# Pacing of the routing-list scatter on the GpSimd queue in the shared-expert stage

A Trainium2 kernel in raw Bass, reviewed for correctness before it was run.

## The reference

~~~python
import numpy as np
import jax
import jax.numpy as jnp
def _softmax(x, axis=-1):
    return jax.nn.softmax(x, axis=axis)
def _gelu(x):
    return jax.nn.gelu(x, approximate=True)
def _silu(x):
    return jax.nn.silu(x)
def _sigmoid(x):
    return jax.nn.sigmoid(x)
def _layernorm(x, axis=-1, eps=1e-05):
    m = jnp.mean(x, axis=axis, keepdims=True)
    v = jnp.var(x, axis=axis, keepdims=True)
    return (x - m) / jnp.sqrt(v + eps)
def _scatter_add(tgt, idx, src, axis=0):
    return tgt.at[idx].add(src)
def _segment_sum(src, seg, n):
    return jax.ops.segment_sum(src, seg, n)
kernel_name = 'mk_xattn_ffn_d2_seqx_r2_1b20c8'
def setup_inputs(seed: int=0):
    np.random.seed(seed)
    _w = jnp.asarray
    def _rec_inputs():
        import jax
        import jax.numpy as jnp
        _rk = jax.random.key(seed)
        x = -0.0003929 + 0.9999 * jax.random.normal(jax.random.fold_in(_rk, 1), (8, 512, 512), jnp.float32)
        _lenS = 512 - jax.random.randint(jax.random.fold_in(_rk, 7), (8,), 0, max(1, 512 // 4) + 1, jnp.int32)
        _lenS2 = 120 - jax.random.randint(jax.random.fold_in(_rk, 8), (8,), 0, max(1, 120 // 4) + 1, jnp.int32)
        _ctx_1024P = jax.random.normal(jax.random.fold_in(_rk, 11), (8, 16, 512), jnp.float32)
        _ctx_1024c = jax.random.dirichlet(jax.random.fold_in(_rk, 511), 0.3 * jnp.ones((16,), jnp.float32), (8, 120))
        _ctx_1024t = jnp.einsum('bsk,bkd->bsd', _ctx_1024c, _ctx_1024P)
        _ctx_1024t = _ctx_1024t * jax.lax.rsqrt(jnp.mean(jnp.square(_ctx_1024t)) + 1e-12) * 0.953939
        ctx_1024 = 2.81802e-05 + 1.00001 * (_ctx_1024t + 0.3 * jax.random.normal(jax.random.fold_in(_rk, 611), (8, 120, 512), jnp.float32))
        return (x, ctx_1024)
    x, ctx_1024 = _rec_inputs()
    def _L0_xattn_setup():
        import jax, jax.numpy as jnp
        import numpy as np
        EMBED = 512
        B, I, J = (8, 1024, 1024)
        SCALE = EMBED ** (-0.5)
        key = jax.random.key(seed)
        ks = jax.random.split(key, 5)
        s = EMBED ** (-0.5)
        return {'q_in': jax.random.normal(ks[0], (B, I, EMBED), dtype=jnp.float32), 'k_v': jax.random.normal(ks[1], (B, J, EMBED), dtype=jnp.float32), 'Wq': jax.random.normal(ks[2], (EMBED, EMBED), dtype=jnp.float32) * s, 'bq': jnp.zeros((EMBED,), dtype=jnp.float32), 'Wk': jax.random.normal(ks[3], (EMBED, EMBED), dtype=jnp.float32) * s, 'bk': jnp.zeros((EMBED,), dtype=jnp.float32), 'Wv': jax.random.normal(ks[4], (EMBED, EMBED), dtype=jnp.float32) * s, 'bv': jnp.zeros((EMBED,), dtype=jnp.float32)}
    _L0_xattn_all = _L0_xattn_setup()
    _L0_xattn_in = {k: v for k, v in _L0_xattn_all.items() if k in ('Wq', 'bq', 'Wk', 'bk', 'Wv', 'bv')}
    del _L0_xattn_all
    def _L0_ffn_setup():
        import jax, jax.numpy as jnp
        import numpy as np
        INT8_MAX = 127.0
        def _absmax_scale(x, axes):
            amax = jnp.max(jnp.abs(x), axis=axes, keepdims=True)
            return jnp.maximum(amax, 1e-12) / INT8_MAX
        key = jax.random.key(seed)
        k1, k2 = jax.random.split(key)
        lhs = jax.random.normal(k1, (4, 4096, 512), dtype=jnp.float32)
        rhs = jax.random.normal(k2, (512, 512), dtype=jnp.float32)
        return {'lhs': lhs, 'rhs': rhs}
    _L0_ffn_all = _L0_ffn_setup()
    _L0_ffn_in = {k: v for k, v in _L0_ffn_all.items() if k in ('rhs',)}
    del _L0_ffn_all
    def _L1_xattn_setup():
        import jax, jax.numpy as jnp
        import numpy as np
        D_MODEL = 512
        N_HEADS = 16
        HEAD_DIM = D_MODEL // N_HEADS
        key = jax.random.key(seed)
        k1, k2, k3, k4, k5, k6 = jax.random.split(key, 6)
        B, T_q, T_kv = (4, 512, 2048)
        s = 1.0 / np.sqrt(D_MODEL)
        return {'query': jax.random.normal(k1, (B, T_q, D_MODEL), dtype=jnp.float32), 'kv_source': jax.random.normal(k2, (B, T_kv, D_MODEL), dtype=jnp.float32), 'w_q': jax.random.normal(k3, (D_MODEL, D_MODEL), dtype=jnp.float32) * s, 'w_k': jax.random.normal(k4, (D_MODEL, D_MODEL), dtype=jnp.float32) * s, 'w_v': jax.random.normal(k5, (D_MODEL, D_MODEL), dtype=jnp.float32) * s, 'w_o': jax.random.normal(k6, (D_MODEL, D_MODEL), dtype=jnp.float32) * s}
    _L1_xattn_all = _L1_xattn_setup()
    _L1_xattn_in = {k: v for k, v in _L1_xattn_all.items() if k in ('w_q', 'w_k', 'w_v', 'w_o')}
    del _L1_xattn_all
    def _L1_ffn_setup():
        import jax, jax.numpy as jnp
        import numpy as np
        B, S, H = (2, 1024, 512)
        E_DYN, E_FIX = (8, 1)
        I_DYN, I_FIX = (256, 1024)
        TOP_K = 4
        TOP_P = 0.75
        JITTER_EPS = 0.1
        CAPACITY_FACTOR = 1.25
        MIN_CAPACITY = 4
        def _sparse_mixer(scores):
            T = scores.shape[0]
            rows = jnp.arange(T)
            masked_scores = scores
            mults, sels = ([], [])
            for _ in range(TOP_K):
                thr = jnp.max(masked_scores, axis=-1, keepdims=True)
                sel = jnp.argmax(masked_scores, axis=-1)
                factor = jnp.maximum(jnp.abs(scores), jnp.abs(thr))
                jmask = (thr - scores) / factor > 2.0 * JITTER_EPS
                gates = jax.nn.softmax(jnp.where(jmask, -jnp.inf, masked_scores), axis=-1)
                mult = jnp.take_along_axis(gates, sel[:, None], axis=-1)[:, 0]
                masked_scores = masked_scores.at[rows, sel].set(-jnp.inf)
                mults.append(mult)
                sels.append(sel)
            return (jnp.stack(mults, axis=-1), jnp.stack(sels, axis=-1))
        key = jax.random.key(seed)
        k = jax.random.split(key, 8)
        sc = 0.02
        return {'hidden_states': jax.random.normal(k[0], (B, S, H), jnp.float32), 'gate_w': jax.random.normal(k[1], (E_DYN + E_FIX, H), jnp.float32) * sc, 'dyn_gate_w': jax.random.normal(k[2], (E_DYN, I_DYN, H), jnp.float32) * sc, 'dyn_up_w': jax.random.normal(k[3], (E_DYN, I_DYN, H), jnp.float32) * sc, 'dyn_down_w': jax.random.normal(k[4], (E_DYN, H, I_DYN), jnp.float32) * sc, 'sh_gate_w': jax.random.normal(k[5], (E_FIX, I_FIX, H), jnp.float32) * sc, 'sh_up_w': jax.random.normal(k[6], (E_FIX, I_FIX, H), jnp.float32) * sc, 'sh_down_w': jax.random.normal(k[7], (E_FIX, H, I_FIX), jnp.float32) * sc}
    _L1_ffn_all = _L1_ffn_setup()
    _L1_ffn_in = {k: v for k, v in _L1_ffn_all.items() if k in ('gate_w', 'dyn_gate_w', 'dyn_up_w', 'dyn_down_w', 'sh_gate_w', 'sh_up_w', 'sh_down_w')}
    del _L1_ffn_all
    return {'x': x, 'ctx_1024': ctx_1024, 'L0_xattn_Wq': _L0_xattn_in['Wq'], 'L0_xattn_bq': _L0_xattn_in['bq'], 'L0_xattn_Wk': _L0_xattn_in['Wk'], 'L0_xattn_bk': _L0_xattn_in['bk'], 'L0_xattn_Wv': _L0_xattn_in['Wv'], 'L0_xattn_bv': _L0_xattn_in['bv'], 'L0_ffn_rhs': _L0_ffn_in['rhs'], 'L1_xattn_w_q': _L1_xattn_in['w_q'], 'L1_xattn_w_k': _L1_xattn_in['w_k'], 'L1_xattn_w_v': _L1_xattn_in['w_v'], 'L1_xattn_w_o': _L1_xattn_in['w_o'], 'L1_ffn_gate_w': _L1_ffn_in['gate_w'], 'L1_ffn_dyn_gate_w': _L1_ffn_in['dyn_gate_w'], 'L1_ffn_dyn_up_w': _L1_ffn_in['dyn_up_w'], 'L1_ffn_dyn_down_w': _L1_ffn_in['dyn_down_w'], 'L1_ffn_sh_gate_w': _L1_ffn_in['sh_gate_w'], 'L1_ffn_sh_up_w': _L1_ffn_in['sh_up_w'], 'L1_ffn_sh_down_w': _L1_ffn_in['sh_down_w']}
def reference(x, ctx_1024, L0_xattn_Wq, L0_xattn_bq, L0_xattn_Wk, L0_xattn_bk, L0_xattn_Wv, L0_xattn_bv, L0_ffn_rhs, L1_xattn_w_q, L1_xattn_w_k, L1_xattn_w_v, L1_xattn_w_o, L1_ffn_gate_w, L1_ffn_dyn_gate_w, L1_ffn_dyn_up_w, L1_ffn_dyn_down_w, L1_ffn_sh_gate_w, L1_ffn_sh_up_w, L1_ffn_sh_down_w):
    import jax
    import jax.numpy as jnp
    def _L0_xattn_ref(q_in, k_v, Wq, bq, Wk, bk, Wv, bv):
        import jax, jax.numpy as jnp
        import numpy as np
        EMBED = 512
        B, I, J = (8, 1024, 1024)
        SCALE = EMBED ** (-0.5)
        q = q_in @ Wq + bq
        k = k_v @ Wk + bk
        v = k_v @ Wv + bv
        sim = jnp.einsum('bid,bjd->bij', q, k) * SCALE
        attn = jax.nn.softmax(sim, axis=-1)
        out = jnp.einsum('bij,bjd->bid', attn, v)
        return out
    def _L0_ffn_ref(lhs, rhs):
        import jax, jax.numpy as jnp
        import numpy as np
        INT8_MAX = 127.0
        def _absmax_scale(x, axes):
            amax = jnp.max(jnp.abs(x), axis=axes, keepdims=True)
            return jnp.maximum(amax, 1e-12) / INT8_MAX
        lhs_scale = _absmax_scale(lhs, (2,))
        rhs_scale = _absmax_scale(rhs, (0,))
        q_lhs = jnp.clip(jnp.round(lhs / lhs_scale), -INT8_MAX, INT8_MAX).astype(jnp.int8)
        q_rhs = jnp.clip(jnp.round(rhs / rhs_scale), -INT8_MAX, INT8_MAX).astype(jnp.int8)
        acc = jax.lax.dot_general(q_lhs, q_rhs, (((2,), (0,)), ((), ())), preferred_element_type=jnp.int32)
        return acc.astype(jnp.float32) * lhs_scale * rhs_scale
    def _L1_xattn_ref(query, kv_source, w_q, w_k, w_v, w_o):
        import jax, jax.numpy as jnp
        import numpy as np
        D_MODEL = 512
        N_HEADS = 16
        HEAD_DIM = D_MODEL // N_HEADS
        B, T_q, _ = query.shape
        T_kv = kv_source.shape[1]
        q = (query @ w_q.T).reshape(B, T_q, N_HEADS, HEAD_DIM)
        k = (kv_source @ w_k.T).reshape(B, T_kv, N_HEADS, HEAD_DIM)
        v = (kv_source @ w_v.T).reshape(B, T_kv, N_HEADS, HEAD_DIM)
        scale = HEAD_DIM ** (-0.5)
        attn = jax.nn.softmax(jnp.einsum('bqhd,bkhd->bhqk', q, k) * scale, axis=-1)
        out = jnp.einsum('bhqk,bkhd->bqhd', attn, v).reshape(B, T_q, D_MODEL)
        return out @ w_o.T
    def _L1_ffn_ref(hidden_states, gate_w, dyn_gate_w, dyn_up_w, dyn_down_w, sh_gate_w, sh_up_w, sh_down_w):
        import jax, jax.numpy as jnp
        import numpy as np
        B, S, H = (2, 1024, 512)
        E_DYN, E_FIX = (8, 1)
        I_DYN, I_FIX = (256, 1024)
        TOP_K = 4
        TOP_P = 0.75
        JITTER_EPS = 0.1
        CAPACITY_FACTOR = 1.25
        MIN_CAPACITY = 4
        def _sparse_mixer(scores):
            T = scores.shape[0]
            rows = jnp.arange(T)
            masked_scores = scores
            mults, sels = ([], [])
            for _ in range(TOP_K):
                thr = jnp.max(masked_scores, axis=-1, keepdims=True)
                sel = jnp.argmax(masked_scores, axis=-1)
                factor = jnp.maximum(jnp.abs(scores), jnp.abs(thr))
                jmask = (thr - scores) / factor > 2.0 * JITTER_EPS
                gates = jax.nn.softmax(jnp.where(jmask, -jnp.inf, masked_scores), axis=-1)
                mult = jnp.take_along_axis(gates, sel[:, None], axis=-1)[:, 0]
                masked_scores = masked_scores.at[rows, sel].set(-jnp.inf)
                mults.append(mult)
                sels.append(sel)
            return (jnp.stack(mults, axis=-1), jnp.stack(sels, axis=-1))
        Bv, Sv, Hv = hidden_states.shape
        T = Bv * Sv
        x = hidden_states.reshape(T, Hv)
        full_logits = x @ gate_w.T
        dyn_logits = full_logits[:, :E_DYN]
        probs = jax.nn.softmax(dyn_logits, axis=-1)
        sorted_p = jnp.sort(probs, axis=-1)[:, ::-1]
        csum = jnp.cumsum(sorted_p, axis=-1)
        dyn_k = jnp.minimum(jnp.sum(csum < TOP_P, axis=-1) + 1, TOP_K)
        mult, sel = _sparse_mixer(dyn_logits)
        slot_valid = jnp.arange(TOP_K)[None, :] < dyn_k[:, None]
        mult = jnp.where(slot_valid, mult, 0.0)
        rows = jnp.arange(T)
        rw = jnp.zeros((T, E_DYN), x.dtype).at[rows[:, None], sel].add(mult)
        rw = rw / jnp.sum(rw, axis=-1, keepdims=True)
        mask_dyn = (rw > 0).astype(jnp.int32)
        cap = max(int(np.ceil(T / E_DYN * CAPACITY_FACTOR)), MIN_CAPACITY)
        mask_dyn = mask_dyn * (jnp.cumsum(mask_dyn, axis=0) <= cap)
        expert_mask = jnp.concatenate([mask_dyn, jnp.ones((T, E_FIX), jnp.int32)], axis=-1)
        maskf = expert_mask.astype(x.dtype)
        gw = jax.nn.softmax(jnp.where(expert_mask == 0, -jnp.inf, full_logits), axis=-1)
        gd = rw * jnp.sum(gw[:, :E_DYN], axis=-1, keepdims=True)
        global_w = jnp.concatenate([gd, gw[:, E_DYN:]], axis=-1) * maskf
        g = jnp.einsum('th,eih->tei', x, dyn_gate_w)
        u = jnp.einsum('th,eih->tei', x, dyn_up_w)
        y_dyn = jnp.einsum('tei,ehi->teh', jax.nn.silu(g) * u, dyn_down_w)
        out = jnp.einsum('te,teh->th', global_w[:, :E_DYN], y_dyn)
        gs = jnp.einsum('th,fih->tfi', x, sh_gate_w)
        us = jnp.einsum('th,fih->tfi', x, sh_up_w)
        y_sh = jnp.einsum('tfi,fhi->tfh', jax.nn.silu(gs) * us, sh_down_w)
        out = out + jnp.einsum('tf,tfh->th', global_w[:, E_DYN:], y_sh)
        return out.reshape(Bv, Sv, Hv)
    x = x + _L0_xattn_ref(_layernorm(x, axis=-1), ctx_1024, L0_xattn_Wq, L0_xattn_bq, L0_xattn_Wk, L0_xattn_bk, L0_xattn_Wv, L0_xattn_bv)
    x = x + _L0_ffn_ref(_layernorm(x, axis=-1), L0_ffn_rhs)
    x = x + _L1_xattn_ref(_layernorm(x, axis=-1), ctx_1024, L1_xattn_w_q, L1_xattn_w_k, L1_xattn_w_v, L1_xattn_w_o)
    x = x + _L1_ffn_ref(_layernorm(x, axis=-1), L1_ffn_gate_w, L1_ffn_dyn_gate_w, L1_ffn_dyn_up_w, L1_ffn_dyn_down_w, L1_ffn_sh_gate_w, L1_ffn_sh_up_w, L1_ffn_sh_down_w)
    return x
_drawn_inputs = setup_inputs
def setup_inputs(seed=0):
    import zlib
    import numpy as np
    out = dict(_drawn_inputs(seed))
    spreads = {'L0_xattn_bq': (0.0, 0.336), 'L0_xattn_bk': (0.0, 0.8), 'L0_xattn_bv': (0.0, 0.1)}
    factors = {'L1_xattn_w_q': 6.261,
     'L1_xattn_w_k': 6.255,
     'L1_ffn_gate_w': 8.0,
     'L1_ffn_dyn_gate_w': 8.0,
     'L1_ffn_dyn_up_w': 8.0,
     'L1_ffn_dyn_down_w': 8.0,
     'L1_ffn_sh_gate_w': 8.0,
     'L1_ffn_sh_up_w': 8.0,
     'L1_ffn_sh_down_w': 8.0}
    for name, (base, spread) in spreads.items():
        noise = np.random.default_rng([zlib.crc32(name.encode()), seed]).standard_normal(out[name].shape)
        drawn = base * np.exp(spread * noise) if base else spread * noise
        out[name] = jnp.asarray(drawn.astype(out[name].dtype))
    for name, factor in factors.items():
        out[name] = (out[name] * factor).astype(out[name].dtype)
    return out
~~~

## The kernel before

This version passed the check below.

Parts that the change does not touch are left out, as marked.

~~~python
import concourse.bass as bass
from concourse import mybir
from contextlib import ExitStack
f32 = mybir.dt.float32
f16 = mybir.dt.float16
bf16 = mybir.dt.bfloat16
u32 = mybir.dt.uint32
ALU = mybir.AluOpType
ACT = mybir.ActivationFunctionType
AX = mybir.AxisListType
P = 128
B, S, D = 8, 512, 512
J = 120
T = B * S
NT = T // P
TB = S // P
KC = D // P
JB = B * J
HEADS, DH = 16, 32
HC = P // DH
E = 8
IE, IS = 256, 1024
CAP = 640
EPS = 1e-5
WS = 64.0
HS = 1.0 / 16
CT = CAP // P
WN = 2 * KC * IE + IE // P * D
PARTS = [slice(n * WN // 3, (n + 1) * WN // 3) for n in range(3)]
SC0 = float(D) ** -0.5
SC1 = float(DH) ** -0.5
PASSES = ((0, 0), (1, 0), (0, 1))
COPIES = 3
ROUND = 1.5 * 2.0 ** 23
# ... lines 35 to 43 left out
class Scope:
# ... lines 45 to 47 left out
    def sb(self, name, shape, dt=f32):
        return self.ctx.enter_context(self.nc.sbuf_tensor(self.stage + name, shape, dt))
    def ps(self, name, shape, dt=f32):
        return self.ctx.enter_context(self.nc.psum_tensor(self.stage + name, shape, dt))
    def sem(self, name):
        handle = self.nc.alloc_semaphore(self.stage + name)
# ... lines 54 to 103 left out
def front(nc, g, io):
    LEAD, LAG = 8, 7
    NH = JB // 2
    KN = HC * KC * J
    with ExitStack() as ctx:
# ... lines 109 to 193 left out
        NJ = len(jobs)
        REAL = ("v0", "m0", "k1", "v1")
        FIRST = -2
# ... lines 197 to 218 left out
        SPLITS = ["L0_Wv", "L1_wvT", "L1_wkT", "L1_wqT", "L1_woT"]
# ... lines 220 to 843 left out
def attention1(nc, g, io):
    LEAD, LAG = 6, 5
    PLACE = (1, 0, 2, 3)
# ... lines 847 to 1076 left out
                def rows_high(u):
                    if live(u):
                        act.wait_ge(s["xt_mm"], u + 1)
                        need(act, s["q_mm"], u - 1)
                        act.activation(xT[:, u % 2, 0], ps_x[:, :, :], ACT.Copy).then_inc(s["xt_hi"], 1)
                def output_high(u):
                    if live(u):
                        act.wait_ge(s["o_tr"], u + 1)
                        need(act, s["y_mm"], u - 1)
                        act.activation(oT[:, u % 2, 0], ps_x[:, :, :], ACT.Copy).then_inc(s["o_hi"], 1)
                def gate_high(u):
                    if live(u):
                        act.wait_ge(s["g_tr"], u + 1)
                        need(act, s["l_mm"], u - 1)
                        need(act, gt_out[u % 2], 16 * (u // 2))
                        act.activation(gT[:, u % 2, 0], ps_g[:, :, :], ACT.Copy).then_inc(s["g_hi"], 1)
                def step(t):
                    prob_high(t - 1, 0)
                    query_high(t + 1)
                    rows_high(t + 2)
                    prob_high(t - 1, 1)
                    exps(t - 1, 3)
                    prob_high(t - 1, 2)
                    exps(t, 0)
                    exps(t, 1)
                    prob_high(t - 1, 3)
                    output_high(t - 2)
                    gate_high(t - 4)
                    exps(t, 2)
                    if t == NT + 1:
                        for n in range(2):
                            act.wait_ge(g.keys_in[n], 16 * COPIES * B // 2)
                        tokens(act, g, io, 0, 0, xs_in)
                    if t == 1:
                        act.wait_ge(gw_in, 16)
                        act.activation(gws[:, 0], gwf[:, :, :], ACT.Copy, scale=WS).then_inc(gw_hi, 1)
                steps(step)
                act.wait_ge(xs_in, 16 * TB)
            @block.tensor
            def _(pe):
                def scores(u, c):
                    if not live(u):
                        return
                    b = u // TB
                    if c == 0:
                        pe.wait_ge(q_in[u % 2], 16 * COPIES * (u // 2 + 1))
                    if c == 0 and u % TB == 0:
                        pe.wait_ge(g.keys_in[b % 2], 16 * COPIES * (b // 2 + 1))
                    need(pe, c4["exp"], KC * u + c - 1)
                    for h in range(HC):
                        last = pe.matmul(ps_s[c % 2][:, h, :], g.queries[0:3 * DH, u % 2, h, c * P:(c + 1) * P],
                                         g.keys[0:3 * DH, b % 2, h, c * J:(c + 1) * J], start=True, stop=True)
                    last.then_inc(c4["s_mm"], 1)
                def prob_transposed(u, c):
                    if not live(u):
                        return
                    pe.wait_ge(c4["exp"], KC * u + c + 1)
                    need(pe, c4["p_lo"], KC * u + c - 1)
                    for h in range(HC):
                        last = pe.transpose(ps_p[c % 2][0:J, h, :], prob[:, c, h, :], g.ident[:, :])
                    last.then_inc(c4["p_mm"], 1)
                def outputs(u, c):
                    if not live(u):
                        return
                    if c == PLACE.index(0):
                        need(pe, s["of"], u)
                    pe.wait_ge(c4["p_lo"], KC * u + c + 1)
                    for h in range(HC):
                        cols = slice((c * HC + h) * DH, (c * HC + h + 1) * DH)
                        for n, (a, b) in enumerate(((0, 0), (0, 1), (1, 0))):
                            last = pe.matmul(ps_o[:, cols], pT[0:J, c, a, h, :], g.v1[0:J, b, u // TB, cols],
                                             start=n == 0, stop=n == 2)
                    last.then_inc(c4["o_mm"], 1)
                def transposed(to, src):
                    for k in range(KC):
                        last = pe.transpose(to[:, k, :], src[:, k * P:(k + 1) * P], g.ident[:, :])
                    return last
                def rows_transposed(u):
                    if live(u):
                        pe.wait_ge(ln.ok, u + 1)
                        need(pe, s["xt_lo"], u)
                        need(pe, s["o_lo"], u - 4)
                        transposed(ps_x, ln.xn[:, u % 2]).then_inc(s["xt_mm"], 1)
                def queries(u, half):
                    if not live(u):
                        return
                    if half == 0:
                        pe.wait_ge(s["xt_lo"], u + 1)
                        need(pe, s["q_lo"], u)
                    for mm in (2 * half, 2 * half + 1):
                        last = matmuls(pe, ps_q[:, mm, :], lambda a, k: g.wq1[:, a, k, mm * P:(mm + 1) * P],
                                       lambda a, k: xT[:, u % 2, a, k, :])
                    if half == 1:
                        last.then_inc(s["q_mm"], 1)
                def output_transposed(u):
                    if live(u):
                        pe.wait_ge(s["of"], u + 1)
                        need(pe, s["o_lo"], u)
                        need(pe, s["xt_lo"], min(u + 5, NT))
                        need(pe, s["l_ok"], u - 2)
                        transposed(ps_x, of).then_inc(s["o_tr"], 1)
                def product(u, half):
                    if not live(u):
                        return
                    if half == 0:
                        pe.wait_ge(s["o_lo"], u + 1)
                        need(pe, s["x_new"], u)
                        need(pe, s["g_lo"], u - 1)
                    for k in (2 * half, 2 * half + 1):
                        for n, (a, b) in enumerate(PASSES):
                            last = pe.matmul(ps_y[:, :], oT[:, u % 2, a, k, :], g.wo1[:, b, k, :],
                                             start=k == 0 and n == 0, stop=k == KC - 1 and n == 2)
                    if half == 1:
                        last.then_inc(s["y_mm"], 1)
                def gate_transposed(u):
                    if live(u):
                        pe.wait_ge(lg.ok, u + 1)
                        need(pe, s["x_new"], min(u + 2, NT))
                        need(pe, s["g_lo"], u)
                        transposed(ps_g, lg.xn[:, u % 2]).then_inc(s["g_tr"], 1)
                def gate_logits(u):
                    if live(u):
                        pe.wait_ge(s["g_lo"], u + 1)
                        need(pe, s["xt_lo"], min(u + 8, NT))
                        need(pe, s["o_lo"], min(u + 3, NT))
                        need(pe, s["l_ok"], u)
                        pe.wait_ge(gw_lo, 1)
                        matmuls(pe, ps_l, lambda a, k: gT[:, u % 2, a, k, :], lambda a, k: gws[:, a, k, :]).then_inc(s["l_mm"], 1)
                def step(t):
                    outputs(t - 2, 0)
                    outputs(t - 2, 2)
                    prob_transposed(t - 1, 0)
                    scores(t - 1, 3)
                    outputs(t - 2, 3)
                    rows_transposed(t + 2)
                    prob_transposed(t - 1, 1)
                    scores(t, 0)
                    product(t - 3, 0)
                    prob_transposed(t - 1, 2)
                    gate_logits(t - 5)
                    queries(t + 2, 0)
                    scores(t, 1)
                    product(t - 3, 1)
                    prob_transposed(t - 1, 3)
                    outputs(t - 1, 1)
                    output_transposed(t - 2)
                    scores(t, 2)
                    gate_transposed(t - 4)
                    queries(t + 2, 1)
                steps(step)
TOPK = 4
TOP_P = 0.75
JITTER2 = 0.2
BIG = 1e30
OFF = float(1 << 20)
class Route:
    def __init__(self, m, g):
        A = lambda name: m.sb(name, [P, NT, E])
        V = lambda name: m.sb(name, [P, NT, 1])
        sm, alive, absl, rev, eq, pr, diff, fac, ex, keep = (
            A(n) for n in ("sm", "alive", "absl", "rev", "eq", "pr", "diff", "fac", "ex", "keep"))
        oh = [A(f"oh{k}") for k in range(TOPK)]
        rw, sel, pos, kept, wgt, slot = (A(n) for n in ("rw", "sel", "pos", "kept", "wgt", "slot"))
        cum0, cum1 = sm, absl
        thr = [V(f"thr{k}") for k in range(TOPK)]
        mult = [V(f"mult{k}") for k in range(TOPK)]
        mx, athr, z, z8, csum, valid, rsum, sd, sk = (
            V(n) for n in ("mx", "athr", "z", "z8", "csum", "valid", "rsum", "sd", "sk"))
        pk = [V(f"pk{k}") for k in range(1, TOPK)]
        full = m.sb("full", [P, NT, E + 1])
        selb = m.sb("selb", [P, NT, E], bf16)
        tri = m.sb("tri", [P, P], bf16)
        one = m.sb("one", [P, P], bf16)
        erow = m.sb("erow", [P, NT, E], mybir.dt.int32)
        token = m.sb("token", [P, NT, 1], mybir.dt.int32)
        blank = m.sb("blank", [P, E * CAP // P, 2], mybir.dt.int32)
        load = m.sb("load", [P, NT, TOPK, 2], u32)
        index = m.sb("index", [P, NT, TOPK], u32)
        counts = m.sb("counts", [P, 2, NT, E])
        done = m.sem("done")
        consts, exp_in, exp_out, sel_ok, count_mm, counted, lists, blank_out, listed = (
            m.sem(n) for n in ("consts", "exp_in", "exp_out", "sel_ok", "count_mm", "counted", "lists", "blank_out", "listed"))
        wide = lambda v: v[:, :, 0:1].to_broadcast([P, NT, E])
        def constants(pool, io):
            pool.iota(erow[:, :, :], pattern=[[0, NT], [1, E]], base=0, channel_multiplier=0).then_inc(consts, 1)
            pool.iota(token[:, :, :], pattern=[[P, NT], [0, 1]], base=0, channel_multiplier=1).then_inc(consts, 1)
            pool.iota(blank[:, :, 0:1].rearrange("p (e n) c -> p e n c", e=E),
                      pattern=[[0, E], [P, CAP // P], [0, 1]], base=T, channel_multiplier=1).then_inc(consts, 1)
            pool.memset(blank[:, :, 1:2], 0).then_inc(consts, 1)
            pool.memset(one[:, :], 1.0).then_inc(consts, 1)
            pool.wait_ge(consts, 5)
            pool.affine_select(out=tri[:, :], in_=one[:, :], compare_op=ALU.is_ge, fill=0.0, base=0,
                               pattern=[[1, P]], channel_multiplier=-1).then_inc(consts, 1)
            pool.wait_ge(consts, 6)
            pool.dma_start(io["lists"].rearrange("(n p) c -> p n c", p=P), blank[:, :, :].bitcast(u32)).then_inc(blank_out, 16)
            pool.wait_ge(blank_out, 16)
        def scatter(pool, io):
            pool.wait_ge(lists, 1)
            for t in range(NT):
                for k in range(TOPK):
                    pool.indirect_dma_start(
                        out=io["lists"], out_offset=bass.IndirectOffsetOnAxis(ap=index[:, t, k:k + 1], axis=0),
                        in_=load[:, t, k, :], in_offset=None, bounds_check=E * CAP - 1, oob_is_err=False) \
                        .then_inc(listed, 16)
            pool.wait_ge(listed, 16 * NT * TOPK)
        def exponentials(act, unit):
            if unit % 2 == 1 and unit < 2 * TOPK:
                act.wait_ge(exp_in, unit // 2 + 1)
                act.activation(ex[:, :, :], diff[:, :, :], ACT.Exp, scale=-1.0).then_inc(exp_out, 1)
            if unit == 2 * TOPK:
                for k in range(1, TOPK):
                    act.wait_ge(exp_in, TOPK + k)
                    act.activation(pk[k - 1][:, :, :], pk[k - 1][:, :, :], ACT.Exp).then_inc(exp_out, 1)
            if unit == 2 * TOPK + 5:
                act.wait_ge(exp_in, 2 * TOPK)
                act.activation(full[:, :, :], full[:, :, :], ACT.Exp).then_inc(exp_out, 1)
        def count(pe, bank):
            pe.wait_ge(consts, 6)
            pe.wait_ge(sel_ok, 1)
            pe.matmul(bank[:, 0], tri[:, :], selb[:, :, :], start=True, stop=True)
            pe.matmul(bank[:, 1], one[:, :], selb[:, :, :], start=True, stop=True).then_inc(count_mm, 1)
        def counted_wait(pe):
            pe.wait_ge(counted, 1)
        def pieces(dve, bank):
            chained = [0]
            def link(ins):
                chained[0] += 1
                ins.then_inc(done, 1)
                dve.wait_ge(done, chained[0])
            lg = g.logits[:, :, 0:E]
            tt, ts, stt = dve.tensor_tensor, dve.tensor_scalar, dve.scalar_tensor_tensor
            reduce = dve.tensor_reduce
            dve.wait_ge(consts, 6)
            link(dve.memset(alive[:, :, :], 1.0))
            link(dve.tensor_copy(sm[:, :, :], lg))
            link(stt(absl[:, :, :], lg, -1.0, lg, ALU.mult, ALU.max))
            link(ts(rev[:, :, :], erow[:, :, :], -1.0, float(E), ALU.mult, ALU.add))
            for k in range(TOPK):
                link(reduce(thr[k][:, :, :], sm[:, :, :], AX.X, ALU.max))
                link(tt(eq[:, :, :], sm[:, :, :], wide(thr[k]), ALU.is_equal))
                link(tt(pr[:, :, :], eq[:, :, :], rev[:, :, :], ALU.mult))
                link(reduce(mx[:, :, :], pr[:, :, :], AX.X, ALU.max))
                link(tt(oh[k][:, :, :], pr[:, :, :], wide(mx), ALU.is_equal))
                link(tt(fac[:, :, :], wide(thr[k]), lg, ALU.subtract))
                link(stt(athr[:, :, :], thr[k][:, :, :], -1.0, thr[k][:, :, :], ALU.mult, ALU.max))
                link(tt(keep[:, :, :], absl[:, :, :], wide(athr), ALU.max))
                link(stt(keep[:, :, :], keep[:, :, :], JITTER2, fac[:, :, :], ALU.mult, ALU.is_ge))
                link(tt(keep[:, :, :], keep[:, :, :], alive[:, :, :], ALU.mult))
                ts(diff[:, :, :], fac[:, :, :], 0.0, None, ALU.max).then_inc(exp_in, 1)
                yield
                dve.wait_ge(exp_out, k + 1)
                if k == 0:
                    link(reduce(z8[:, :, :], ex[:, :, :], AX.X, ALU.add))
                link(tt(keep[:, :, :], keep[:, :, :], ex[:, :, :], ALU.mult))
                link(reduce(z[:, :, :], keep[:, :, :], AX.X, ALU.add))
                link(dve.reciprocal(mult[k][:, :, :], z[:, :, :]))
                link(tt(alive[:, :, :], alive[:, :, :], oh[k][:, :, :], ALU.subtract))
                link(stt(sm[:, :, :], oh[k][:, :, :], -BIG, sm[:, :, :], ALU.mult, ALU.add))
                if k < TOPK - 1:
                    yield
            for k in range(1, TOPK):
                tt(pk[k - 1][:, :, :], thr[k][:, :, :], thr[0][:, :, :], ALU.subtract).then_inc(exp_in, 1)
            yield
            link(dve.reciprocal(z8[:, :, :], z8[:, :, :]))
            link(dve.tensor_copy(csum[:, :, :], z8[:, :, :]))
            link(tt(rw[:, :, :], oh[0][:, :, :], wide(mult[0]), ALU.mult))
            link(dve.tensor_copy(rsum[:, :, :], mult[0][:, :, :]))
            link(dve.tensor_copy(sel[:, :, :], oh[0][:, :, :]))
            for k in range(1, TOPK):
                link(ts(valid[:, :, :], csum[:, :, :], TOP_P, None, ALU.is_lt))
                dve.wait_ge(exp_out, TOPK + k)
                link(tt(pk[k - 1][:, :, :], pk[k - 1][:, :, :], z8[:, :, :], ALU.mult))
                link(tt(csum[:, :, :], csum[:, :, :], pk[k - 1][:, :, :], ALU.add))
                link(tt(mult[k][:, :, :], mult[k][:, :, :], valid[:, :, :], ALU.mult))
                link(tt(rsum[:, :, :], rsum[:, :, :], mult[k][:, :, :], ALU.add))
                link(tt(eq[:, :, :], oh[k][:, :, :], wide(mult[k]), ALU.mult))
                link(tt(rw[:, :, :], rw[:, :, :], eq[:, :, :], ALU.add))
                link(tt(eq[:, :, :], oh[k][:, :, :], wide(valid), ALU.mult))
                link(tt(sel[:, :, :], sel[:, :, :], eq[:, :, :], ALU.add))
                if k < TOPK - 1:
                    yield
            dve.tensor_copy(selb[:, :, :], sel[:, :, :]).then_inc(sel_ok, 1)
            link(dve.reciprocal(rsum[:, :, :], rsum[:, :, :]))
            link(tt(rw[:, :, :], rw[:, :, :], wide(rsum), ALU.mult))
            yield
            dve.wait_ge(count_mm, 1)
            dve.tensor_copy(counts[:, :, :, :], bank).then_inc(counted, 1)
            dve.wait_ge(counted, 1)
            link(dve.tensor_copy(cum0[:, :, :], counts[:, 1, :, :]))
            a, b, n = cum0, cum1, 1
            while n < NT:
                link(dve.tensor_copy(b[:, 0:n, :], a[:, 0:n, :]))
                link(tt(b[:, n:NT, :], a[:, n:NT, :], a[:, 0:NT - n, :], ALU.add))
                a, b, n = b, a, 2 * n
            link(tt(pos[:, :, :], a[:, :, :], counts[:, 1, :, :], ALU.subtract))
            link(tt(pos[:, :, :], pos[:, :, :], counts[:, 0, :, :], ALU.add))
            link(stt(kept[:, :, :], pos[:, :, :], float(CAP), sel[:, :, :], ALU.is_le, ALU.mult))
            yield
            link(ts(eq[:, :, :], kept[:, :, :], BIG, -BIG, ALU.mult, ALU.add))
            link(tt(full[:, :, 0:E], lg, eq[:, :, :], ALU.add))
            link(dve.tensor_copy(full[:, :, E:E + 1], g.logits[:, :, E:E + 1]))
            link(reduce(mx[:, :, :], full[:, :, :], AX.X, ALU.max))
            tt(full[:, :, :], full[:, :, :], mx[:, :, 0:1].to_broadcast([P, NT, E + 1]), ALU.subtract).then_inc(exp_in, 1)
            yield
            dve.wait_ge(exp_out, 2 * TOPK)
            link(reduce(z[:, :, :], full[:, :, :], AX.X, ALU.add))
            link(reduce(sd[:, :, :], full[:, :, 0:E], AX.X, ALU.add))
            link(dve.reciprocal(z[:, :, :], z[:, :, :]))
            link(ts(z[:, :, :], z[:, :, :], 1 / (WS * HS), None, ALU.mult))
            link(tt(g.gsh[:, :, :], full[:, :, E:E + 1], z[:, :, :], ALU.mult))
            link(tt(sd[:, :, :], sd[:, :, :], z[:, :, :], ALU.mult))
            link(tt(wgt[:, :, :], rw[:, :, :], wide(sd), ALU.mult))
            link(tt(wgt[:, :, :], wgt[:, :, :], kept[:, :, :], ALU.mult))
            yield
            link(stt(slot[:, :, :], erow[:, :, :], float(CAP), pos[:, :, :], ALU.mult, ALU.add))
            link(ts(slot[:, :, :], slot[:, :, :], -1.0 - OFF, None, ALU.add))
            link(tt(slot[:, :, :], slot[:, :, :], kept[:, :, :], ALU.mult))
            for k in range(TOPK):
                if k == TOPK // 2:
                    yield
                link(tt(eq[:, :, :], oh[k][:, :, :], slot[:, :, :], ALU.mult))
                link(reduce(sk[:, :, :], eq[:, :, :], AX.X, ALU.add))
                link(ts(index[:, :, k:k + 1], sk[:, :, :], OFF, None, ALU.add))
                link(tt(eq[:, :, :], oh[k][:, :, :], wgt[:, :, :], ALU.mult))
                link(reduce(load[:, :, k, 1:2].bitcast(f32), eq[:, :, :], AX.X, ALU.add))
                link(dve.tensor_copy(load[:, :, k, 0:1], token[:, :, :]))
            dve.tensor_copy(sk[:, :, :], sk[:, :, :]).then_inc(lists, 1)
            yield
        self.constants, self.scatter, self.exponentials = constants, scatter, exponentials
        self.count, self.counted_wait, self.pieces = count, counted_wait, pieces
def expert_weights(sp, g, io, e, c):
    to, done = g.ex_raw[:, c], g.ex_w_in[c]
    sp.dma_start(to[:, 0:KC * IE].rearrange("p (k n) -> p k n", k=KC),
                 io["dyn_gT"][e, :, :].rearrange("(k p) n -> p k n", p=P)).then_inc(done, 16)
    sp.dma_start(to[:, KC * IE:2 * KC * IE].rearrange("p (k n) -> p k n", k=KC),
                 io["dyn_uT"][e, :, :].rearrange("(k p) n -> p k n", p=P)).then_inc(done, 16)
    sp.dma_start(to[:, 2 * KC * IE:WN].rearrange("p (k n) -> p k n", k=IE // P),
                 io["dyn_dT"][e, :, :].rearrange("(k p) n -> p k n", p=P)).then_inc(done, 16)
def gather_rows(pool, g, io, e):
    for n in range(CT):
        pool.indirect_dma_start(
            out=g.ex_rows[:, e % 2, n, :], out_offset=None, in_=io["xn_rows"],
            in_offset=bass.IndirectOffsetOnAxis(ap=g.ex_slots[:, e * CT + n, 0:1], axis=0)).then_inc(g.ex_x_in[e % 2], 16)
def shared(nc, g, io):
    NC = IS // P
    with ExitStack() as ctx:
        m = Scope(nc, ctx, "shared")
        xT = g.xs
        sg = m.sb("sg", [P, 2, S])
        hf = m.sb("hf", [P, 2, S])
        hid = m.sb("hid", [P, 2, 2, S], f16)
        res = g.res
        gsh = m.sb("gsh", [P, NT, 1])
        wd = m.sb("wd", [P, 2, NC, D], f16)
        wd_raw = m.sb("wd_raw", [P, NC, D])
        g.gsh = gsh
        ps_g = [m.ps(f"ps_g{i}", [P, S]) for i in range(2)]
        ps_u = [m.ps(f"ps_u{i}", [P, S]) for i in range(2)]
        ps_y = [m.ps(f"ps_y{i}", [P, D]) for i in range(TB)]
        s = {n: m.sem(n) for n in ("g_mm", "u_mm", "silu", "hf", "h_hi", "h_lo", "d_mm", "y_ok", "warm", "wd_hi", "wd_lo", "kept", "w0_hi", "w0_lo")}
        wd_in = [m.sem(f"wd_in{n}") for n in range(2)]
        x_in = [m.sem(f"x_in{n}") for n in range(2)]
        out_done, slots_in = g.out_done, m.sem("slots_in")
        routing = Route(m, g)
        bank = ps_u[0][:, :].rearrange("p (a t e) -> p a t e", a=2, e=E)
        BORROW = NC + 4
        kept = wd_raw[:, 0:TB]
        def ok(b):
            return not isinstance(b, int) or 0 <= b < B
        with nc.Block() as block:
            @block.sync
            def _(sp):
                def step(b, d):
                    if ok(b + 1) and not (isinstance(b, int) and b < 0):
                        c = (d + 1) % 2
                        need(sp, s["u_mm"], NC * b)
                        tokens(sp, g, io, b + 1, c, x_in[c])
                    if isinstance(b, int) and b == -1:
                        down_rows = io["sh_dT"].rearrange("(c p) n -> p c n", p=P)
                        for n in range(2):
                            cs = slice(n * NC // 2, (n + 1) * NC // 2)
                            sp.dma_start(wd_raw[:, cs], down_rows[:, cs]).then_inc(wd_in[n], 16)
                    if ok(b - 1):
                        for i in range(TB):
                            sp.wait_ge(s["y_ok"], TB * (b - 1) + i + 1)
                            sp.dma_start(io["out"][bass.ds(((b - 1) * TB + i) * P, P), :], res[:, i]).then_inc(out_done, 16)
                    if isinstance(b, int) and b == B - 2:
                        for e in range(2):
                            expert_weights(sp, g, io, e, e)
                pipeline(sp, step, 1, 1, B, 2)
            @block.gpsimd
            def _(pool):
                routing.constants(pool, io)
                routing.scatter(pool, io)
                pool.dma_start(g.ex_slots[:, :, :], io["lists"].rearrange("(n p) c -> p n c", p=P)).then_inc(slots_in, 16)
                pool.wait_ge(slots_in, 16)
                pool.wait_ge(s["y_ok"], NT - 2 * TB)
                for e in range(2):
                    gather_rows(pool, g, io, e)
            @block.scalar
            def _(act):
# ... lines 1478 to 1580 left out
def experts(nc, g, io):
    HN = CAP // 2
    NI = IE // P
    with ExitStack() as ctx:
# ... lines 1585 to 1598 left out
        UNITS = [(h, i) for h in range(2) for i in range(NI)]
# ... lines 1600 to 1761 left out
def program(nc, io, out):
    Scope.semaphores = []
    with ExitStack() as ctx:
# ... lines 1765 to 1784 left out
        io["xn_rows"] = nc.dram_tensor("xn_rows", [T + CAP, D], f32, kind="Internal").ap()
        io["xt_tiles"] = nc.dram_tensor("xt_tiles", [NT, P, 2 * KC * P], f16, kind="Internal").ap()
        io["q_rows"] = nc.dram_tensor("q_rows", [NT, P, 2, KC * P], f16, kind="Internal").ap()
        io["k_rows"] = nc.dram_tensor("k_rows", [B, P, 2, KC * J], f16, kind="Internal").ap()
        io["lists"] = nc.dram_tensor("lists", [E * CAP, 2], u32, kind="Internal").ap()
        with ExitStack() as actx:
# ... lines 1791 to 1795 left out
            KN, QN = HC * KC * J, HC * KC * P
# ... lines 1797 to 1834 left out
def kernel(**inputs):
# ... lines 1836 to 1840 left out
    io = {name: nc.dram_tensor("in_" + name, v.shape, mybir.dt.from_np(v.dtype), kind="ExternalInput").ap()
          for name, v in arrays.items()}
    out = nc.dram_tensor("out_rows", (T + CAP, D), f32, kind="ExternalOutput").ap()
# ... lines 1844 to 1847 left out
~~~

## The change

The routing stage scatters 128 small groups of (token, weight) pairs into the per-expert lists in DRAM, one indirect DMA for each token tile and top-k slot. The change paces this loop so that GpSimd does not queue all the scatters at once: before each scatter it waits on `listed` for the completions of earlier ones, leaving about one outstanding. The closing wait for all scatters stays, so the lists are complete before the slots are read back.

~~~diff
--- before.py
+++ after.py
@@ -1273,8 +1273,9 @@
         def scatter(pool, io):
             pool.wait_ge(lists, 1)
             for t in range(NT):
                 for k in range(TOPK):
+                    need(pool, listed, 16 * (t * TOPK + k - 1))
                     pool.indirect_dma_start(
                         out=io["lists"], out_offset=bass.IndirectOffsetOnAxis(ap=index[:, t, k:k + 1], axis=0),
                         in_=load[:, t, k, :], in_offset=None, bounds_check=E * CAP - 1, oob_is_err=False) \
                         .then_inc(listed, 16)
~~~

## The check

The check is the build for the chip, then a run in the instruction-level simulator with its race detector on. The run must end, and the outputs must be finite and agree with the reference within bounds. The ways it can end:

A. it passes
B. a data race: two accesses to the same memory (SBUF, PSUM or DRAM) that nothing orders, a PSUM bank conflict among them
C. a semaphore race: a wait that different increments can meet, or an increment or clear that is not ordered with a wait and can change what the wait sees
D. deadlock or hang: instructions wait on each other for ever, whether the build finds the cycle, the simulator stops, or the run times out
E. NaN or inf turns up in an output or on the way
F. wrong values: finite, but they differ from the reference by more than the check allows
G. a read of memory that was never written or still holds another tile's data, or an access out of bounds
H. the build refuses the kernel: no space, an operand or instruction that the hardware rules do not allow, or a check of the builder such as low-precision accumulation
I. the chip stops the program with an error

## The review, before the run

**What changes.** The only new instruction is `need(pool, listed, 16 * (t * TOPK + k - 1))`, ahead of each indirect DMA. With NT = 32 and TOPK = 4 there are 128 scatters; let i = t*TOPK + k. All of them increment one semaphore, `listed`, by 16.

**Deadlock.** Before scatter i, exactly i scatters have been issued, so `listed` can reach 16·i. The wait asks for 16·(i−1), which is always reachable. At i = 0 the argument is −16 and at i = 1 it is 0. The body of `need` is not shown, but `need(pe, s["q_lo"], u)` and `need(act, s["q_mm"], u - 1)` already pass zero and negative counts. The last paced wait is 2016 of 2032 issued, and the closing wait is 2048 of 2048. No other engine waits on `listed`, and nothing the scatters need comes later on the GpSimd queue. Safe.

**Data ordering.**
- `index` and `load` are written on VectorE through the `link` chain. The final copy's `.then_inc(lists, 1)` follows that chain, and `pool.wait_ge(lists, 1)` still precedes the loop. Safe.
- The blank fill of `io["lists"]` is drained by `pool.wait_ge(blank_out, 16)`. Safe.
- The scatters were unordered among themselves before the change, and that version passed. Extra waits add no new overlap.
- The read into `g.ex_slots` follows the full `pool.wait_ge(listed, 16 * NT * TOPK)`. Safe.

**Shapes, space, numerics.** No tile, bank, offset or dtype changes. The bounds check and the `OFF` encoding for dropped rows are untouched. Values, NaN and unwritten reads are as before. A later finish of the scatter only delays the expert gather.

**The semaphore itself: the place that deserves the least trust.**
- Before the change, `listed` had a single wait, for the sum of every increment, so only one set of increments could satisfy it.
- Now the wait at i = 2 (t = 0, k = 2) asks for 16 while scatters 0 and 1 are both issued. Neither had to finish before the other was issued, because the waits at i = 0 and i = 1 are empty.
- The value 16 can come from scatter 0 alone, scatter 1 alone, or a mixture such as 9 from one and 7 from the other.
- At i = 3 the wait asks for 32 out of 48 possible, and so on to i = 127. Every nonempty paced wait has one scatter's worth of slack, so it never identifies which scatter finished.

The Trainium skill's "DMA: Bandwidth & Descriptors" page says that a DMA's increments come separately from its engines. It adds that two DMAs in flight on one semaphore can satisfy a threshold before the earlier has landed, and that sharing an issuing queue does not order completion.

The rest of the kernel avoids this pattern. Several of its overlapping transfers use alternating semaphores, as in `q_in[u % 2]`, `gt_out[u % 2]`, `g.ex_x_in[e % 2]` and `x_in[c]`. Even the two halves of one weight load on the sync queue get `wd_in[0]` and `wd_in[1]`.

No consumer depends on the intermediate waits, so stale data would not result and the final values would be right. The race detector judges the wait itself, and this wait can be met by different increments. Two repairs are available. One is to wait for `16 * (t * TOPK + k)`, which drains fully. The other is to alternate two semaphores by the parity of i, waiting on each for its own previous total.

**What would make it pass.** A detector that treats completions of one GpSimd queue as ordered would take threshold 16·(i−1) to mean scatters 0 to i−2. No visible line shows that it does, and the per-slot semaphores suggest that it does not.

Chances: A 22%, B 2%, C 71%, D 2%, E 0.5%, F 1%, G 0.5%, H 0.5%, I 0.5%.

Forecast: C.

## The result

The version failed with a semaphore race.

~~~text
SemaphoreRace: Pool (I-15655) waits for semaphore $133 shared_listed >= 16, which can be met by Pool (I-15649) (incremented it to 16) and also by Pool (I-15652) (incremented it to 32): on hardware the wait may pass after either.
~~~

## The repair

A later version passed the same check. Against the failing version:

~~~diff
--- before.py
+++ after.py
@@ -1248,44 +1248,46 @@
         tri = m.sb("tri", [P, P], bf16)
         one = m.sb("one", [P, P], bf16)
         erow = m.sb("erow", [P, NT, E], mybir.dt.int32)
         token = m.sb("token", [P, NT, 1], mybir.dt.int32)
         blank = m.sb("blank", [P, E * CAP // P, 2], mybir.dt.int32)
         load = m.sb("load", [P, NT, TOPK, 2], u32)
         index = m.sb("index", [P, NT, TOPK], u32)
         counts = m.sb("counts", [P, 2, NT, E])
         done = m.sem("done")
-        consts, exp_in, exp_out, sel_ok, count_mm, counted, lists, blank_out, listed = (
-            m.sem(n) for n in ("consts", "exp_in", "exp_out", "sel_ok", "count_mm", "counted", "lists", "blank_out", "listed"))
+        consts, exp_in, exp_out, sel_ok, count_mm, counted, lists, blank_out = (
+            m.sem(n) for n in ("consts", "exp_in", "exp_out", "sel_ok", "count_mm", "counted", "lists", "blank_out"))
+        listed = [m.sem(f"listed{n}") for n in range(2)]
         wide = lambda v: v[:, :, 0:1].to_broadcast([P, NT, E])
         def constants(pool, io):
             pool.iota(erow[:, :, :], pattern=[[0, NT], [1, E]], base=0, channel_multiplier=0).then_inc(consts, 1)
             pool.iota(token[:, :, :], pattern=[[P, NT], [0, 1]], base=0, channel_multiplier=1).then_inc(consts, 1)
             pool.iota(blank[:, :, 0:1].rearrange("p (e n) c -> p e n c", e=E),
                       pattern=[[0, E], [P, CAP // P], [0, 1]], base=T, channel_multiplier=1).then_inc(consts, 1)
             pool.memset(blank[:, :, 1:2], 0).then_inc(consts, 1)
             pool.memset(one[:, :], 1.0).then_inc(consts, 1)
             pool.wait_ge(consts, 5)
             pool.affine_select(out=tri[:, :], in_=one[:, :], compare_op=ALU.is_ge, fill=0.0, base=0,
                                pattern=[[1, P]], channel_multiplier=-1).then_inc(consts, 1)
             pool.wait_ge(consts, 6)
             pool.dma_start(io["lists"].rearrange("(n p) c -> p n c", p=P), blank[:, :, :].bitcast(u32)).then_inc(blank_out, 16)
             pool.wait_ge(blank_out, 16)
         def scatter(pool, io):
             pool.wait_ge(lists, 1)
             for t in range(NT):
                 for k in range(TOPK):
-                    need(pool, listed, 16 * (t * TOPK + k - 1))
+                    need(pool, listed[k % 2], 16 * ((t * TOPK + k) // 2))
                     pool.indirect_dma_start(
                         out=io["lists"], out_offset=bass.IndirectOffsetOnAxis(ap=index[:, t, k:k + 1], axis=0),
                         in_=load[:, t, k, :], in_offset=None, bounds_check=E * CAP - 1, oob_is_err=False) \
-                        .then_inc(listed, 16)
-            pool.wait_ge(listed, 16 * NT * TOPK)
+                        .then_inc(listed[k % 2], 16)
+            for n in range(2):
+                pool.wait_ge(listed[n], 16 * NT * TOPK // 2)
         def exponentials(act, unit):
             if unit % 2 == 1 and unit < 2 * TOPK:
                 act.wait_ge(exp_in, unit // 2 + 1)
                 act.activation(ex[:, :, :], diff[:, :, :], ACT.Exp, scale=-1.0).then_inc(exp_out, 1)
             if unit == 2 * TOPK:
                 for k in range(1, TOPK):
                     act.wait_ge(exp_in, TOPK + k)
                     act.activation(pk[k - 1][:, :, :], pk[k - 1][:, :, :], ACT.Exp).then_inc(exp_out, 1)
             if unit == 2 * TOPK + 5:
~~~

## Why

**The lines.** The change adds `need(pool, listed, 16 * (t * TOPK + k - 1))` before a scatter that ends in `.then_inc(listed, 16)`. All 128 scatters use that one semaphore. Write i = t*TOPK + k.

**The arithmetic.**
- At i = 0 the threshold is −16, and at i = 1 it is 0. Neither waits for any scatter, so scatters 0 and 1 can both be in flight.
- At i = 2 (t = 0, k = 2) the threshold is 16. Two scatters have been issued, which together will add 32.
- Either scatter alone can bring `listed` to 16, because nothing makes scatter 1 finish after scatter 0.

The message is this wait. A threshold of 16 occurs only at i = 2, so the waiting I-15655 belongs to that trip. Only scatters 0 and 1 can have incremented the semaphore by then, so I-15649 ("incremented it to 16") and I-15652 ("incremented it to 32") are those two.

The pattern continues past i = 2. Every later paced wait asks for 16·(i−1) when 16·i has been issued, so it always leaves one scatter's worth of slack. The last one asks for 2016 of 2032.

Before the change, `pool.wait_ge(listed, 16 * NT * TOPK)` was the only wait on `listed`. It asks for 2048 of 2048, every increment is needed to meet it, and that version passed.

**The repair.** Three edits work together.
- `listed = [m.sem(f"listed{n}") for n in range(2)]` with `.then_inc(listed[k % 2], 16)` gives alternate scatters separate semaphores. TOPK is 4, so k % 2 equals i % 2 and the alternation holds from one t to the next.
- `need(pool, listed[k % 2], 16 * ((t * TOPK + k) // 2))` asks for everything issued so far on that semaphore. Before scatter i, exactly i // 2 scatters of its parity have been issued. At i = 2 the wait is for 16 of 16 on `listed[0]`, which only scatter 0 can supply. At i = 3 it is 16 of 16 on `listed[1]`, from scatter 1.
- The closing loop waits for `16 * NT * TOPK // 2`, which is 1024, on each semaphore. Each parity has 64 scatters, and 64 × 16 = 1024, so the lists are still complete before they are read into `g.ex_slots`.

Each semaphore now has at most one scatter in flight at a time, because scatter i is issued only after scatter i−2 has completed. This cures the fault and does not merely silence the check. The wait now proves that scatter i−2 has landed, and scatter i−1 may still be outstanding, so the pacing depth that the failing line aimed at is kept.

Removing `"listed"` from the tuple of names only makes room for the list. The shown diff touches nothing else.

**Not settled.** A single semaphore with the threshold raised to `16 * (t * TOPK + k)` would also need every increment issued so far, as the `link` helper's `dve.wait_ge(done, chained[0])` does. It would allow only one scatter in flight; not run. The evidence also does not show what the pacing gains, since the unpaced version passed the same check.

## On a chip

The wait is truly ambiguous on a chip: the Trainium skill's "DMA: Bandwidth & Descriptors" page says DMAs sharing a semaphore can satisfy a threshold before the earlier one has landed. In this code no wrong value should follow, because no instruction relies on an intermediate wait, `index` and `load` are not rewritten during the loop, and the closing wait takes all 2048. What is lost is the pacing guarantee, since the 16 missing increments may be spread over several scatters; whether that would do any harm is not shown.

## The review in hindsight

The forecast was right, and for the reason the tool gave. The deciding step was to set each threshold beside the amount already issued: "the wait at i = 2 (t = 0, k = 2) asks for 16 while scatters 0 and 1 are both issued." The message names that threshold and two increments that can meet it.

The review also kept two questions apart: whether data would come out wrong, which it denied because the closing wait is complete, and whether the wait itself is ambiguous. That stopped the correct final values from arguing for a pass. The second of its two proposed repairs, alternating semaphores by parity with each waiting for its own previous total, is the one that passed.

Its remaining doubt, whether completions on one GpSimd queue count as ordered, is now answered for these indirect DMAs in this checker only as far as a wait on the semaphore they share goes: there they do not.

## What to carry to other kernels

When a wait is added inside a loop of DMAs to keep some in flight, compare its threshold with the total already issued on that semaphore. If the threshold is smaller, and nothing earlier (a wait or an explicit drain) already proves that the DMAs it is meant to count are complete, different DMAs can meet it, even when all come from one queue and the final wait is complete. Give each in-flight slot its own semaphore and wait there for everything issued on it, then give every one of those semaphores its own closing total.
